# A change to a kernel

A Trainium2 kernel in raw Bass. Each change is traced through the code before it is run; then its result is given, and at the end why.

## The inputs

From the reference program:

~~~python
kernel_name = 'mk_adaln_ffn_d1_seqx_r8_69b75e'
_drawn_inputs = setup_inputs
def setup_inputs(seed: int=0):
    np.random.seed(seed)
    _w = jnp.asarray
    def _rec_inputs():
        import jax
        import jax.numpy as jnp
        _rk = jax.random.key(seed)
        x = -0.000125 + 0.9999 * jax.random.normal(jax.random.fold_in(_rk, 1), (128, 32, 512), jnp.float32)
        _lenS = 32 - jax.random.randint(jax.random.fold_in(_rk, 7), (128,), 0, max(1, 32 // 4) + 1, jnp.int32)
        _lenS2 = 32 - jax.random.randint(jax.random.fold_in(_rk, 8), (128,), 0, max(1, 32 // 4) + 1, jnp.int32)
        itok_B_0_7 = jax.random.randint(jax.random.fold_in(_rk, 11), (128,), 0, 8, jnp.int32)
        return (x, itok_B_0_7)
    x, itok_B_0_7 = _rec_inputs()
    def _L0_cond_setup():
        import jax, jax.numpy as jnp
        import numpy as np
        TOP_K = 2
        LANG_BIAS = 5.0
        SCALING = 32.0 / 16.0
        LANGUAGE_PAD_ID = -1
        key = jax.random.key(seed)
        ks = jax.random.split(key, 6)
        B, T, D, O, E, R = (4, 256, 512, 512, 8, 16)
        x = jax.random.normal(ks[0], (B, T, D), dtype=jnp.float32)
        language_ids = jax.random.randint(ks[1], (B,), 0, E).astype(jnp.int64)
        W = jax.random.normal(ks[2], (O, D), dtype=jnp.float32) * (1.0 / np.sqrt(D))
        Wr = jax.random.normal(ks[3], (E, D), dtype=jnp.float32) * (1.0 / np.sqrt(D))
        A = jax.random.normal(ks[4], (E, R, D), dtype=jnp.float32) * (1.0 / np.sqrt(D))
        Bm = jax.random.normal(ks[5], (O, R), dtype=jnp.float32) * 0.0
        Bm = jnp.broadcast_to(Bm, (E, O, R)) + jax.random.normal(ks[5], (E, O, R), dtype=jnp.float32) * 0.02
        return {'x': x, 'language_ids': language_ids, 'W': W, 'Wr': Wr, 'A': A, 'B': Bm}
    _L0_cond_all = _L0_cond_setup()
    _L0_cond_in = {k: v for k, v in _L0_cond_all.items() if k in ('W', 'Wr', 'A', 'B')}
    del _L0_cond_all
    def _L0_ffn_setup():
        import jax, jax.numpy as jnp
        import numpy as np
        D_IN, D_OUT = (512, 512)
        B, S = (2, 256)
        key = jax.random.key(seed)
        kx, kw = jax.random.split(key)
        x = jax.random.normal(kx, (B, S, D_IN), dtype=jnp.float32)
        w = jax.random.normal(kw, (D_IN, D_OUT), dtype=jnp.float32)
        sign = jnp.where(w >= 0, 1.0, -1.0).astype(jnp.float32)
        scale = jnp.abs(w).mean().astype(jnp.float32)
        return {'x': x, 'sign': sign, 'scale': scale}
    _L0_ffn_all = _L0_ffn_setup()
    _L0_ffn_in = {k: v for k, v in _L0_ffn_all.items() if k in ('sign', 'scale')}
    del _L0_ffn_all
    return {'x': x, 'itok_B_0_7': itok_B_0_7, 'L0_cond_W': _L0_cond_in['W'], 'L0_cond_Wr': _L0_cond_in['Wr'], 'L0_cond_A': _L0_cond_in['A'], 'L0_cond_B': _L0_cond_in['B'], 'L0_ffn_sign': _L0_ffn_in['sign'], 'L0_ffn_scale': _L0_ffn_in['scale']}
def setup_inputs(seed=0):
    import zlib
    import numpy as np
    out = dict(_drawn_inputs(seed))
    spreads = {}
    factors = {'L0_cond_Wr': 3.679}
    for name, (base, spread) in spreads.items():
        noise = np.random.default_rng([zlib.crc32(name.encode()), seed]).standard_normal(out[name].shape)
        drawn = base * np.exp(spread * noise) if base else spread * noise
        out[name] = jnp.asarray(drawn.astype(out[name].dtype))
    for name, factor in factors.items():
        out[name] = (out[name] * factor).astype(out[name].dtype)
    return out
~~~

## The kernel

This version passes the check below.

~~~python
import concourse.bass as bass
from concourse import mybir
from contextlib import ExitStack
FP32 = mybir.dt.float32
BF16 = mybir.dt.bfloat16
FP32R = mybir.dt.float32r
INT32 = mybir.dt.int32
UINT32 = mybir.dt.uint32
ALU = mybir.AluOpType
ACT = mybir.ActivationFunctionType
P = 128
Q = 32
LANG_BIAS = 5.0
SCALING = 32.0 / 16.0
def adaln_ffn_kernel(nc: bass.Bass, x, lang_ids, W, Wr, A, B, sign, scale, out):
    BATCH, TILES, D = x.shape
    O = W.shape[0]
    E, R = A.shape[0], A.shape[1]
    ER = E * R
    NQ = P // Q
    KC = D // P
    OC = O // P
    HEAD = E + ER
    WIDE = HEAD + D
    Y0 = D // 2
    BANKS = ((0, 0, HEAD + Y0), (1, HEAD + Y0, WIDE))
    assert BATCH == P and ER == P and D % (NQ * Q) == 0 and HEAD + Y0 <= 512 and O == KC * P
    WARM_UPS = 19
    HALF = D // 2
    EARLY = 1
    RING = 4
    x_load = x.rearrange("(g b) t (i c) -> i b t g c", b=Q, i=NQ)
    w_load = W.rearrange("(j p) d -> p j d", p=P)
    sign_load = sign.rearrange("(j p) n -> p j n", p=P)
    a_load = A.rearrange("e r d -> (e r) d").rearrange("(g b) (i c) -> i b g c", b=Q, i=NQ)
    wr_load = Wr.rearrange("e (i c) -> i e c", i=NQ)
    b_load = B.rearrange("e (j p) r -> j p e r", p=P)
    ctx = ExitStack()
    with ctx:
        def sb(name, shape, dt=FP32):
            return ctx.enter_context(nc.sbuf_tensor(name, shape, dt))
        def sem(name):
            return ctx.enter_context(nc.semaphore(name))
        w_in = sb("w_in", [P, OC, D])
        sign_in = sb("sign_in", [P, OC, D])
        a_in = sb("a_in", [P, NQ, P])
        wr_in = sb("wr_in", [P, P])
        at = sb("at", [P, NQ, KC, Q])
        wrt = sb("wrt", [P, KC, Q])
        b_in = sb("b_in", [P, OC, E, R])
        id_rows = sb("id_rows", [P, Q], INT32)
        ids_in = sb("ids_in", [P, Q], INT32)
        scale_rows = sb("scale_rows", [P, 1])
        scale_spread = sb("scale_spread", [P, Q])
        scale_in = sb("scale_in", [P, Q])
        w_hi = sb("w_hi", [P, OC, KC, NQ, Q], FP32R)
        w_lo = sb("w_lo", [P, OC, KC, NQ, Q], FP32R)
        sign_hi = sb("sign_hi", [P, OC, D], FP32R)
        sign_lo = sb("sign_lo", [P, OC, D], FP32R)
        b_hi = sb("b_hi", [P, OC, E, R], FP32R)
        b_lo = sb("b_lo", [P, OC, E, R], FP32R)
        wide_hi = sb("wide_hi", [P, KC, WIDE], FP32R)
        wide_lo = sb("wide_lo", [P, KC, WIDE], FP32R)
        m_full = sb("m_full", [P, KC, D])
        b2_hi = sb("b2_hi", [P, D], FP32R)
        b2_lo = sb("b2_lo", [P, D], FP32R)
        ident = sb("ident", [P, P])
        eye = sb("eye", [P, KC, D])
        expert_no_int = sb("expert_no_int", [P, E], INT32)
        expert_no = sb("expert_no", [P, E])
        lang = sb("lang", [P, 1])
        bias = sb("bias", [P, E])
        sp = sb("sp", [P, 12])
        exp_neg = sb("exp_neg", [P, 1])
        ln_one = sb("ln_one", [P, 1])
        x_in = [sb(f"x_in{n}", [P, NQ, P]) for n in range(RING)]
        xt = [sb(f"xt{n}", [P, NQ, KC, Q]) for n in range(RING)]
        xt_hi = [sb(f"xt_hi{n}", [P, KC, P], FP32R) for n in range(RING)]
        xt_lo = [sb(f"xt_lo{n}", [P, KC, P], FP32R) for n in range(RING)]
        logits = sb("logits", [P, E])
        top = sb("top", [P, 8])
        top_at = sb("top_at", [P, 8], UINT32)
        top_no = sb("top_no", [P, 2])
        e2 = sb("e2", [P, 1])
        denom = sb("denom", [P, 1])
        rdenom = sb("rdenom", [P, 1])
        second = sb("second", [P, E])
        gate = sb("gate", [P, E])
        h_gated = [sb(f"h_gated{n}", [P, ER]) for n in range(RING)]
        h_moved = [sb(f"h_moved{n}", [P, NQ, Q]) for n in range(RING)]
        ht = sb("ht", [ER, NQ, Q])
        ht_hi = sb("ht_hi", [ER, P], FP32R)
        ht_lo = sb("ht_lo", [ER, P], FP32R)
        y = [sb(f"y{n}", [P, D]) for n in range(RING)]
        pair = [[ctx.enter_context(nc.psum_tensor(f"pair{n}{k}", [P, 512], FP32)) for k in range(2)]
                for n in range(RING)]
        p_b2 = pair[3][0]
        p_m = [pair[1][0], pair[1][1], pair[2][0], pair[2][1]]
        p_ht = {TILES - 3: pair[(TILES - 1) % RING][1], TILES - 2: pair[(TILES - 4) % RING][0],
                TILES - 1: pair[(TILES - 4) % RING][1]}
        a_loaded = sem("a_loaded")
        wr_loaded = sem("wr_loaded")
        w_loaded = [sem(f"w_loaded{j}") for j in range(OC)]
        sign_loaded = [sem(f"sign_loaded{j}") for j in range(OC)]
        b_loaded = sem("b_loaded")
        scale_loaded = sem("scale_loaded")
        ids_loaded = sem("ids_loaded")
        zeroed = sem("zeroed")
        ident_made = sem("ident_made")
        eye_made = sem("eye_made")
        experts_numbered = sem("experts_numbered")
        vec_done = sem("vec_done")
        rows_zeroed = sem("rows_zeroed")
        ids_turned = sem("ids_turned")
        ids_cast = sem("ids_cast")
        bias_made = sem("bias_made")
        exp_neg_made = sem("exp_neg_made")
        neg_abs_made = sem("neg_abs_made")
        ln_one_made = sem("ln_one_made")
        softplus_made = sem("softplus_made")
        wr_zeroed = sem("wr_zeroed")
        head_turned = sem("head_turned")
        head_hi_made = sem("head_hi_made")
        head_lo_made = sem("head_lo_made")
        first_half_made = sem("first_half_made")
        first_sign_made = sem("first_sign_made")
        w_hi_made = sem("w_hi_made")
        early_sign_hi_made = sem("early_sign_hi_made")
        sign_hi_made = sem("sign_hi_made")
        w_lo_made = sem("w_lo_made")
        sign_lo_made = sem("sign_lo_made")
        b_hi_made = sem("b_hi_made")
        b_lo_made = sem("b_lo_made")
        m_summed = sem("m_summed")
        m_full_made = sem("m_full_made")
        m_hi_made = sem("m_hi_made")
        m_lo_made = sem("m_lo_made")
        m_lo_second_made = sem("m_lo_second_made")
        b2_summed = sem("b2_summed")
        b2_hi_made = sem("b2_hi_made")
        b2_lo_made = sem("b2_lo_made")
        x_loaded = [sem(f"x_loaded{n}") for n in range(RING)]
        y_stored = [sem(f"y_stored{n}") for n in range(RING)]
        xt_made = sem("xt_made")
        xt_hi_made = sem("xt_hi_made")
        xt_lo_made = sem("xt_lo_made")
        head_ready = sem("head_ready")
        wide_done = sem("wide_done")
        logits_made = sem("logits_made")
        top_made = sem("top_made")
        top_at_made = sem("top_at_made")
        top_no_made = sem("top_no_made")
        e2_made = sem("e2_made")
        denom_made = sem("denom_made")
        rdenom_made = sem("rdenom_made")
        second_made = sem("second_made")
        gate_made = sem("gate_made")
        h_gated_made = sem("h_gated_made")
        h_arrived = [sem(f"h_arrived{n}") for n in range(RING)]
        ht_made = sem("ht_made")
        ht_turned = sem("ht_turned")
        ht_hi_made = sem("ht_hi_made")
        ht_lo_made = sem("ht_lo_made")
        y_summed = sem("y_summed")
        y_copied = sem("y_copied")
        y_first_copied = sem("y_first_copied")
        last_summed = sem("last_summed")
        last_copied = sem("last_copied")
        last_stored = sem("last_stored")
        block = ctx.enter_context(nc.Block())
        def slot(r, d=0):
            return (r + d) % RING
        def turn(q, r, d=0):
            return q + (r + d) // RING
        LEAD = 2
        LAG = 3
        LATE = TILES - 3
        FIRST = LAG + RING
        LOOPS = (TILES - LEAD - RING - FIRST) // RING
        AFTER = FIRST + RING * LOOPS
        def steps(eng, step, end=TILES + LAG):
            for s in range(FIRST):
                step(s // RING, s % RING, s)
            with eng.Fori(1, 1 + LOOPS) as q:
                for r in range(FIRST - RING, FIRST):
                    step(q, r, None)
            for s in range(AFTER, end):
                step(s // RING, s % RING, s)
        def has(s, d):
            return s is None or 0 <= s + d < TILES
        @block.sync
        def _(sp_eng):
            def load(q, r, t):
                for i in range(NQ):
                    sp_eng.dma_start(x_in[r % RING][Q * i:Q * i + Q, :, :], x_load[i, :, t, :, :])\
                        .then_inc(x_loaded[r % RING], 16)
            def store(q, r, d):
                sp_eng.wait_ge(y_copied, RING * q + r + d + 1)
                sp_eng.dma_start(out[:, RING * q + r + d, :], y[slot(r, d)][:, :])\
                    .then_inc(y_stored[slot(r, d)], 16)
            def store_last():
                n = (TILES - 1) % RING
                sp_eng.wait_ge(last_copied, 1)
                sp_eng.dma_start(out[:, TILES - 1, 0:Y0], y[n][:, 0:Y0]).then_inc(last_stored, 16)
            for j in range(OC):
                sp_eng.dma_start(w_in[:, j, :], w_load[:, j, :]).then_inc(w_loaded[j], 16)
                if j == 1:
                    sp_eng.wait_ge(rows_zeroed, 2)
                    sp_eng.dma_start(scale_rows[0:P:Q, :], scale.partition_broadcast(NQ)).then_inc(scale_loaded, 16)
            sp_eng.dma_start(sign_in[:, OC - 1, :], sign_load[:, OC - 1, :]).then_inc(sign_loaded[OC - 1], 16)
            load(0, 0, 0)
            for i in range(NQ):
                sp_eng.dma_start(a_in[Q * i:Q * i + Q, :, :], a_load[i, :, :, :]).then_inc(a_loaded, 16)
            for j in range(OC):
                sp_eng.dma_start(b_in[:, j, :, :], b_load[j, :, :, :]).then_inc(b_loaded, 16)
            for t in range(1, RING):
                load(0, t, t)
            for t in range(RING, RING + 2):
                sp_eng.wait_ge(xt_made, t - RING + 1)
                load(1, t - RING, t)
            def move_h(q, r, d):
                n = slot(r, d)
                sp_eng.wait_ge(h_gated_made, RING * q + r + d + 1)
                for i in range(NQ):
                    sp_eng.dma_start(h_moved[n][Q * i:Q * i + Q, :, :], h_gated[n][:, Q * i:Q * i + Q])\
                        .then_inc(h_arrived[n], 16)
            def turnover(q, r, s):
                if s is None or 0 <= s - LEAD - 1 < LATE:
                    move_h(q, r, -LEAD - 1)
                if s is None or s >= LAG + LEAD:
                    store(q, r, -LAG - LEAD)
            for s in range(LAG + LEAD):
                turnover(s // RING, s % RING, s)
            loops = (LATE - LAG) // RING
            with sp_eng.Fori(1, 1 + loops) as q:
                for r in range(LAG + LEAD - RING, LAG + LEAD):
                    turnover(q, r, None)
            for s in range(LAG + LEAD + RING * loops, TILES + LAG + LEAD - 1):
                turnover(s // RING, s % RING, s)
            store_last()
            sp_eng.wait_ge(last_stored, 16)
            for n in range(RING):
                sp_eng.wait_ge(y_stored[n], 16 * len(range(n, TILES, RING)))
        @block.gpsimd
        def _(pool):
            nc.gpsimd.iota(expert_no_int[:, :], [[1, E]], base=0, channel_multiplier=0)\
                .then_inc(experts_numbered, 1)
            pool.wait_ge(zeroed, 2)
            nc.gpsimd.affine_select(out=ident[:, :], in_=ident[:, :], compare_op=ALU.not_equal, fill=1.0,
                                    base=0, pattern=[[-1, P]], channel_multiplier=1).then_inc(ident_made, 1)
            for j in range(KC):
                part = eye[:, j, :].rearrange("p (i k a) -> p i k a", i=NQ, k=KC)[:, :, j, :]
                nc.gpsimd.affine_select(out=part, in_=part, compare_op=ALU.not_equal, fill=1.0, base=0,
                                        pattern=[[-Q, NQ], [-1, Q]], channel_multiplier=1)\
                    .then_inc(eye_made, 1)
            for j in range(OC):
                if j < EARLY:
                    pool.wait_ge(early_sign_hi_made, j + 1)
                else:
                    pool.wait_ge(sign_hi_made, j - EARLY + 1)
                nc.gpsimd.tensor_tensor(sign_lo[:, j, :], sign_in[:, j, :], sign_hi[:, j, :].bitcast(FP32),
                                        ALU.subtract).then_inc(sign_lo_made, 1)
            def low_x(q, r, d):
                pool.wait_ge(xt_hi_made, RING * q + r + d + 1)
                n = slot(r, d)
                nc.gpsimd.tensor_tensor(xt_lo[n][:, :, :].rearrange("p j (g b) -> p g j b", g=NQ),
                                        xt[n][:, :, :, :],
                                        xt_hi[n][:, :, :].bitcast(FP32).rearrange("p j (g b) -> p g j b", g=NQ),
                                        ALU.subtract).then_inc(xt_lo_made, 1)
            low_x(0, 0, 0)
            pool.wait_ge(ids_turned, 1)
            pool.wait_ge(experts_numbered, 1)
            nc.gpsimd.tensor_copy(expert_no[:, :], expert_no_int[:, :]).then_inc(ids_cast, 1)
            nc.gpsimd.tensor_copy(lang[:, :], ids_in[:, 0:1]).then_inc(ids_cast, 1)
            pool.wait_ge(ids_cast, 2)
            nc.gpsimd.tensor_scalar(bias[:, :], expert_no[:, :], lang[:, 0:1], LANG_BIAS,
                                    ALU.is_equal, ALU.mult).then_inc(bias_made, 1)
            pool.wait_ge(m_hi_made, 2)
            nc.gpsimd.tensor_tensor(wide_lo[:, 1, HEAD:WIDE], m_full[:, 1, :],
                                    wide_hi[:, 1, HEAD:WIDE].bitcast(FP32), ALU.subtract)\
                .then_inc(m_lo_second_made, 1)
            low_x(0, 1, 0)
            def step(q, r, s):
                if has(s, LEAD):
                    low_x(q, r, LEAD)
            steps(pool, step)
        @block.scalar
        def _(act):
            for j in range(OC - 1):
                act.dma_start(sign_in[:, j, :], sign_load[:, j, :]).then_inc(sign_loaded[j], 16)
            nc.scalar.preload_act_table_set("natural_log_exp_and_others")
            for j in range(OC):
                act.wait_ge(w_loaded[j], 16)
                w_parts = w_in[:, j, :].rearrange("p (i k a) -> p k i a", i=NQ, k=KC)
                if j == 0:
                    nc.scalar.activation(w_hi[:, 0, 0:2, :, :], w_parts[:, 0:2, :, :], ACT.Copy)\
                        .then_inc(first_half_made, 1)
                    nc.scalar.activation(w_hi[:, 0, 2:KC, :, :], w_parts[:, 2:KC, :, :], ACT.Copy)\
                        .then_inc(w_hi_made, 1)
                else:
                    nc.scalar.activation(w_hi[:, j, :, :, :], w_parts, ACT.Copy).then_inc(w_hi_made, 1)
                if j >= EARLY:
                    act.wait_ge(sign_loaded[j], 16)
                    nc.scalar.activation(sign_hi[:, j, :], sign_in[:, j, :], ACT.Copy).then_inc(sign_hi_made, 1)
                if j == 2:
                    act.wait_ge(neg_abs_made, 1)
                    nc.scalar.activation(exp_neg[:, :], sp[:, 0:1], ACT.Exp).then_inc(exp_neg_made, 1)
                    act.wait_ge(exp_neg_made, 1)
                    nc.scalar.activation(ln_one[:, :], exp_neg[:, :], ACT.Ln, bias=1.0).then_inc(ln_one_made, 1)
            def high_x(q, r, d, first=False):
                n = slot(r, d)
                act.wait_ge(xt_made, RING * q + r + d + 1)
                if not first:
                    act.wait_ge(wide_done, RING * q + r + d + 1 - RING)
                nc.scalar.activation(xt_hi[n][:, :, :].rearrange("p j (g b) -> p g j b", g=NQ),
                                     xt[n][:, :, :, :], ACT.Copy).then_inc(xt_hi_made, 1)
            act.wait_ge(wr_zeroed, 1)
            act.wait_ge(rows_zeroed, 1)
            for i in range(NQ):
                act.dma_start(wr_in[Q * i:Q * i + E, :], wr_load[i, :, :]).then_inc(wr_loaded, 16)
            act.dma_start(id_rows[0:P:Q, :], lang_ids.rearrange("(g b) -> g b", g=NQ)).then_inc(ids_loaded, 16)
            high_x(0, 0, 0, first=True)
            act.wait_ge(b_loaded, 16 * OC)
            nc.scalar.activation(b_hi[:, :, :, :], b_in[:, :, :, :],
                                 ACT.Copy).then_inc(b_hi_made, 1)
            act.wait_ge(head_turned, 1)
            nc.scalar.activation(wide_hi[:, :, E:HEAD].rearrange("p j (g b) -> p g j b", g=NQ), at[:, :, :, :],
                                 ACT.Copy).then_inc(head_hi_made, 1)
            act.wait_ge(head_turned, 2)
            nc.scalar.activation(wide_hi[:, :, 0:E], wrt[:, :, 0:E], ACT.Copy).then_inc(head_hi_made, 1)
            for k in range(KC):
                act.wait_ge(m_full_made, k + 1)
                nc.scalar.activation(wide_hi[:, k, HEAD:WIDE], m_full[:, k, :], ACT.Copy).then_inc(m_hi_made, 1)
            def load(q, r, d):
                n = slot(r, d)
                act.wait_ge(xt_made, RING * q + r + d + 1 - RING)
                for i in range(NQ):
                    act.dma_start(x_in[n][Q * i:Q * i + Q, :, :], x_load[i, :, RING * q + r + d, :, :])\
                        .then_inc(x_loaded[n], 16)
            high_x(0, 1, 0, first=True)
            act.wait_ge(softplus_made, 1)
            act.wait_ge(b2_summed, 1)
            nc.scalar.activation(b2_hi[:, :], p_b2[:, :], ACT.Copy, scale=sp[:, 11:12]).then_inc(b2_hi_made, 1)
            def high_h(done, late):
                if late is None:
                    act.wait_ge(ht_made, done - LAG + 1)
                    nc.scalar.activation(ht_hi[:, :].rearrange("p (b g) -> p g b", g=NQ), ht[:, :, :], ACT.Copy)\
                        .then_inc(ht_hi_made, 1)
                else:
                    act.wait_ge(ht_turned, late - LATE + 1)
                    act.wait_ge(y_summed, late)
                    nc.scalar.activation(ht_hi[:, :], p_ht[late][:, 0:P], ACT.Copy).then_inc(ht_hi_made, 1)
            def step(q, r, s):
                if s is None or 0 <= s - LAG < LATE:
                    high_h(RING * q + r, None)
                if has(s, -1):
                    act.wait_ge(top_made, RING * q + r)
                    nc.scalar.activation(e2[:, :], top[:, 0:1], ACT.Exp, bias=top[:, 1:2], scale=-1.0)\
                        .then_inc(e2_made, 1)
                if s != 0 and has(s, 1 + RING):
                    load(q, r, 1 + RING)
                if s in (TILES - 1, TILES, TILES + 1):
                    high_h(s, s - 2)
                if has(s, -LAG):
                    n = slot(r, -LAG)
                    act.wait_ge(y_summed, RING * q + r - LAG + 1)
                    if s is None or s - LAG >= RING:
                        act.wait_ge(y_stored[n], 16 * turn(q, r, -LAG))
                    if s != TILES - 1 + LAG:
                        nc.scalar.activation(y[n][:, 0:Y0], pair[n][0][:, HEAD:HEAD + Y0], ACT.Copy)\
                            .then_inc(y_first_copied, 1)
                    nc.scalar.activation(y[n][:, Y0:D], pair[n][1][:, 0:D - Y0], ACT.Copy).then_inc(y_copied, 1)
                if has(s, LEAD):
                    high_x(q, r, LEAD, first=(s is not None and s + LEAD < RING))
            steps(act, step)
            act.wait_ge(y_copied, TILES)
            act.dma_start(out[:, TILES - 1, Y0:D], y[(TILES - 1) % RING][:, Y0:D])\
                .then_inc(y_stored[(TILES - 1) % RING], 16)
        @block.vector
        def _(dve):
            chain = [0]
            def link(ins):
                chain[0] += 1
                ins.then_inc(vec_done, 1)
                dve.wait_ge(vec_done, chain[0])
            nc.vector.memset(id_rows[:, :], 0).then_inc(rows_zeroed, 1)
            nc.vector.memset(scale_rows[:, :], 0.0).then_inc(rows_zeroed, 1)
            nc.vector.memset(scale_spread[:, :], 0.0).then_inc(rows_zeroed, 1)
            nc.vector.memset(ident[:, :], 0.0).then_inc(zeroed, 1)
            nc.vector.memset(wr_in[:, :], 0.0).then_inc(wr_zeroed, 1)
            nc.vector.memset(eye[:, :, :], 0.0).then_inc(zeroed, 1)
            def low_w(j):
                dve.wait_ge(w_hi_made, j + 1)
                nc.vector.tensor_tensor(w_lo[:, j, :, :, :],
                                        w_in[:, j, :].rearrange("p (i k a) -> p k i a", i=NQ, k=KC),
                                        w_hi[:, j, :, :, :].bitcast(FP32), ALU.subtract).then_inc(w_lo_made, 1)
            def turn_x(q, r, d, first=False):
                n = slot(r, d)
                dve.wait_ge(x_loaded[n], 16 * NQ * (turn(q, r, d) + 1))
                if not first:
                    dve.wait_ge(xt_lo_made, RING * q + r + d + 1 - RING)
                nc.vector.transpose(xt[n][:, :, :, :].rearrange("p g j b -> p (g j b)"),
                                    x_in[n][:, :, :].rearrange("p g c -> p (g c)")).then_inc(xt_made, 1)
            for j in range(EARLY):
                dve.wait_ge(sign_loaded[j], 16)
                nc.vector.tensor_copy(sign_hi[:, j, 0:HALF], sign_in[:, j, 0:HALF]).then_inc(first_sign_made, 1)
                nc.vector.tensor_copy(sign_hi[:, j, HALF:D], sign_in[:, j, HALF:D]).then_inc(early_sign_hi_made, 1)
                low_w(j)
            low_w(1)
            dve.wait_ge(scale_loaded, 16)
            dve.wait_ge(rows_zeroed, 3)
            link(nc.vector.tensor_scalar(scale_spread[:, :], scale_spread[:, :], scale_rows[:, 0:1], None, ALU.add))
            link(nc.vector.transpose(scale_in[:, :], scale_spread[:, :]))
            nc.vector.tensor_scalar(sp[:, 0:1], scale_in[:, 0:1], -1.0, scale_in[:, 0:1], ALU.mult, ALU.min)\
                .then_inc(neg_abs_made, 1)
            low_w(2)
            dve.wait_ge(exp_neg_made, 1)
            link(nc.vector.tensor_scalar(sp[:, 1:2], exp_neg[:, :], 1.0, None, ALU.add))
            link(nc.vector.tensor_scalar(sp[:, 2:3], sp[:, 1:2], -1.0, None, ALU.add))
            link(nc.vector.tensor_scalar(sp[:, 3:4], sp[:, 2:3], 0.0, sp[:, 2:3], ALU.is_equal, ALU.add))
            link(nc.vector.reciprocal(sp[:, 4:5], sp[:, 3:4]))
            dve.wait_ge(ln_one_made, 1)
            link(nc.vector.tensor_scalar(sp[:, 5:6], sp[:, 2:3], 0.0, ln_one[:, 0:1], ALU.is_equal, ALU.add))
            link(nc.vector.tensor_scalar(sp[:, 6:7], sp[:, 5:6], sp[:, 4:5], exp_neg[:, 0:1], ALU.mult, ALU.mult))
            link(nc.vector.tensor_scalar(sp[:, 10:11], scale_in[:, 0:1], 0.0, sp[:, 6:7], ALU.max, ALU.add))
            nc.vector.tensor_scalar(sp[:, 11:12], sp[:, 10:11], SCALING, None, ALU.mult).then_inc(softplus_made, 1)
            softplus = sp[:, 10:11]
            low_w(3)
            turn_x(0, 0, 0, first=True)
            dve.wait_ge(a_loaded, 16 * NQ)
            nc.vector.transpose(at[:, :, :, :].rearrange("p g j b -> p (g j b)"),
                                a_in[:, :, :].rearrange("p g c -> p (g c)")).then_inc(head_turned, 1)
            dve.wait_ge(wr_loaded, 16 * NQ)
            nc.vector.transpose(wrt[:, :, :].rearrange("p j b -> p (j b)"), wr_in[:, :]).then_inc(head_turned, 1)
            dve.wait_ge(ids_loaded, 16)
            nc.vector.transpose(ids_in[:, :], id_rows[:, :]).then_inc(ids_turned, 1)
            dve.wait_ge(eye_made, KC)
            def fold(k):
                dve.wait_ge(m_summed, k + 1)
                nc.vector.scalar_tensor_tensor(m_full[:, k, :], p_m[k][:, :], softplus, eye[:, k, :],
                                               ALU.mult, ALU.add).then_inc(m_full_made, 1)
            def low_m(k):
                dve.wait_ge(m_hi_made, k + 1)
                nc.vector.tensor_tensor(wide_lo[:, k, HEAD:WIDE], m_full[:, k, :],
                                        wide_hi[:, k, HEAD:WIDE].bitcast(FP32), ALU.subtract).then_inc(m_lo_made, 1)
            fold(0)
            dve.wait_ge(b_hi_made, 1)
            nc.vector.tensor_tensor(b_lo[:, :, :, :], b_in[:, :, :, :],
                                    b_hi[:, :, :, :].bitcast(FP32), ALU.subtract).then_inc(b_lo_made, 1)
            dve.wait_ge(head_hi_made, 2)
            nc.vector.tensor_tensor(wide_lo[:, :, 0:E], wrt[:, :, 0:E], wide_hi[:, :, 0:E].bitcast(FP32),
                                    ALU.subtract)
            nc.vector.tensor_tensor(wide_lo[:, :, E:HEAD].rearrange("p j (g b) -> p g j b", g=NQ), at[:, :, :, :],
                                    wide_hi[:, :, E:HEAD].bitcast(FP32).rearrange("p j (g b) -> p g j b", g=NQ),
                                    ALU.subtract).then_inc(head_lo_made, 1)
            fold(1)
            fold(2)
            fold(3)
            turn_x(0, 1, 0, first=True)
            low_m(0)
            low_m(2)
            low_m(3)
            def low_b2():
                dve.wait_ge(b2_hi_made, 1)
                nc.vector.scalar_tensor_tensor(b2_lo[:, :], p_b2[:, :], sp[:, 11:12], b2_hi[:, :].bitcast(FP32),
                                               ALU.mult, ALU.subtract).then_inc(b2_lo_made, 1)
            def low_h(done, late):
                dve.wait_ge(ht_hi_made, done - LAG + 1 if late is None else late + 1)
                if late is None:
                    nc.vector.tensor_tensor(ht_lo[:, :].rearrange("p (b g) -> p g b", g=NQ), ht[:, :, :],
                                            ht_hi[:, :].bitcast(FP32).rearrange("p (b g) -> p g b", g=NQ),
                                            ALU.subtract).then_inc(ht_lo_made, 1)
                else:
                    nc.vector.tensor_tensor(ht_lo[:, :], p_ht[late][:, 0:P], ht_hi[:, :].bitcast(FP32),
                                            ALU.subtract).then_inc(ht_lo_made, 1)
            def turn_h(q, r, s):
                n = slot(r, -LAG)
                dve.wait_ge(h_arrived[n], 16 * NQ * (turn(q, r, -LAG) + 1))
                nc.vector.transpose(ht[:, :, :].rearrange("p g b -> p (g b)"),
                                    h_moved[n][:, :, :].rearrange("p g c -> p (g c)")).then_inc(ht_made, 1)
            def step(q, r, s):
                done = RING * q + r
                n = slot(r, -1)
                if s == 1:
                    dve.wait_ge(bias_made, 1)
                if has(s, -1):
                    dve.wait_ge(head_ready, done)
                    nc.vector.tensor_tensor(logits[:, :], pair[n][0][:, 0:E], bias[:, :], ALU.add)\
                        .then_inc(logits_made, 1)
                    dve.wait_ge(logits_made, done)
                if s is None or 0 <= s - LAG < LATE:
                    turn_h(q, r, s)
                if s == TILES:
                    low_h(done, TILES - 3)
                if has(s, -1):
                    nc.vector.max(top[:, :], logits[:, :]).then_inc(top_made, 1)
                if s is None or 0 <= s - LAG < LATE:
                    low_h(done, None)
                if has(s, -1):
                    dve.wait_ge(top_made, done)
                if has(s, LEAD) and s != 1:
                    turn_x(q, r, LEAD, first=(s is not None and s + LEAD < RING))
                if has(s, -1):
                    nc.vector.max_index(top_at[:, :], top[:, :], logits[:, :]).then_inc(top_at_made, 1)
                if has(s, -1):
                    dve.wait_ge(top_at_made, done)
                    nc.vector.tensor_copy(top_no[:, :], top_at[:, 0:2]).then_inc(top_no_made, 1)
                    dve.wait_ge(e2_made, done)
                    nc.vector.tensor_scalar(denom[:, :], e2[:, :], 1.0, None, ALU.add).then_inc(denom_made, 1)
                    dve.wait_ge(top_no_made, done)
                    nc.vector.tensor_scalar(second[:, :], expert_no[:, :], top_no[:, 1:2], e2[:, 0:1],
                                            ALU.is_equal, ALU.mult).then_inc(second_made, 1)
                    dve.wait_ge(denom_made, done)
                    nc.vector.reciprocal(rdenom[:, :], denom[:, :]).then_inc(rdenom_made, 1)
                    if s == TILES:
                        low_h(done, TILES - 2)
                    dve.wait_ge(second_made, done)
                    nc.vector.scalar_tensor_tensor(gate[:, :], expert_no[:, :], top_no[:, 0:1], second[:, :],
                                                   ALU.is_equal, ALU.add).then_inc(gate_made, 1)
                    dve.wait_ge(rdenom_made, done)
                    dve.wait_ge(gate_made, done)
                    nc.vector.scalar_tensor_tensor(
                        h_gated[n][:, :].rearrange("p (e r) -> p e r", e=E),
                        pair[n][0][:, E:HEAD].rearrange("p (e r) -> p e r", e=E), rdenom[:, 0:1],
                        gate[:, :].unsqueeze(2).to_broadcast([P, E, R]), ALU.mult, ALU.mult)\
                        .then_inc(h_gated_made, 1)
                if s == 1:
                    turn_x(q, r, LEAD, first=True)
                    low_b2()
                if s == TILES + 1:
                    low_h(done, TILES - 1)
                if s == TILES - 1 + LAG:
                    n = (TILES - 1) % RING
                    dve.wait_ge(last_summed, 1)
                    dve.wait_ge(y_stored[n], 16 * turn(q, r, -LAG))
                    nc.vector.tensor_copy(y[n][:, 0:Y0], pair[n][0][:, HEAD:HEAD + Y0]).then_inc(last_copied, 1)
            steps(dve, step)
        @block.tensor
        def _(pe):
            def three(out_ap, l_hi, l_lo, r_hi, r_lo, start, stop):
                nc.tensor.matmul(out_ap, l_hi, r_hi, start=start, stop=False, skip_group_check=True)
                nc.tensor.matmul(out_ap, l_hi, r_lo, start=False, stop=False, skip_group_check=True)
                return nc.tensor.matmul(out_ap, l_lo, r_hi, start=False, stop=stop, skip_group_check=True)
            for _ in range(WARM_UPS):
                nc.tensor.matmul(p_b2[:, 0:2 * P], nc.const_aps.tensor(1.0, [P, P], BF16),
                                 nc.const_aps.tensor(1.0, [P, 2 * P], BF16), start=True, stop=True)
            w_cols = lambda part, j, k: part[:, j, k, :, :].rearrange("p i a -> p (i a)")
            def high_high(j):
                pe.wait_ge(w_hi_made, j + 1)
                if j < EARLY:
                    pe.wait_ge(early_sign_hi_made, j + 1)
                else:
                    pe.wait_ge(sign_hi_made, j - EARLY + 1)
                for k in range(KC):
                    nc.tensor.matmul(p_m[k][:, :], w_cols(w_hi, j, k), sign_hi[:, j, :], start=(j == 0), stop=False,
                                     skip_group_check=True)
            def low_high(j):
                pe.wait_ge(w_lo_made, j + 1)
                for k in range(KC):
                    nc.tensor.matmul(p_m[k][:, :], w_cols(w_lo, j, k), sign_hi[:, j, :], start=False, stop=False,
                                     skip_group_check=True)
            def high_low(j):
                pe.wait_ge(sign_lo_made, j + 1)
                for k in range(KC):
                    nc.tensor.matmul(p_m[k][:, :], w_cols(w_hi, j, k), sign_lo[:, j, :], start=False, stop=False,
                                     skip_group_check=True)
            pe.wait_ge(first_half_made, 1)
            pe.wait_ge(first_sign_made, 1)
            for k in range(KC):
                if k == 2:
                    pe.wait_ge(w_hi_made, 1)
                nc.tensor.matmul(p_m[k][:, 0:HALF], w_cols(w_hi, 0, k), sign_hi[:, 0, 0:HALF], start=True, stop=False,
                                 skip_group_check=True)
            pe.wait_ge(early_sign_hi_made, 1)
            for k in range(KC):
                nc.tensor.matmul(p_m[k][:, HALF:D], w_cols(w_hi, 0, k), sign_hi[:, 0, HALF:D], start=False, stop=False,
                                 skip_group_check=True)
            low_high(0)
            high_high(1)
            high_low(0)
            low_high(1)
            high_low(1)
            high_high(2)
            low_high(2)
            high_low(2)
            pe.wait_ge(w_hi_made, OC)
            pe.wait_ge(sign_hi_made, OC - EARLY)
            pe.wait_ge(w_lo_made, OC)
            pe.wait_ge(sign_lo_made, OC)
            for k in range(KC):
                three(p_m[k][:, :], w_cols(w_hi, OC - 1, k), w_cols(w_lo, OC - 1, k),
                      sign_hi[:, OC - 1, :], sign_lo[:, OC - 1, :], False, True).then_inc(m_summed, 1)
            pe.wait_ge(b_hi_made, 1)
            for j in range(OC):
                for part in (sign_hi, sign_lo):
                    nc.tensor.matmul(p_b2[:, :], b_hi[:, j, :, :].rearrange("p e r -> p (e r)"), part[:, j, :],
                                     start=(j == 0 and part is sign_hi), stop=False, skip_group_check=True)
            pe.wait_ge(b_lo_made, 1)
            for j in range(OC):
                last = nc.tensor.matmul(p_b2[:, :], b_lo[:, j, :, :].rearrange("p e r -> p (e r)"), sign_hi[:, j, :],
                                        start=False, stop=(j == OC - 1), skip_group_check=True)
            last.then_inc(b2_summed, 1)
            def wide(r, chunks, cols, opens=False, signals=False):
                n = slot(r)
                for k in chunks:
                    for l, w in ((xt_hi[n], wide_hi), (xt_hi[n], wide_lo), (xt_lo[n], wide_hi)):
                        for bank, lo, hi in cols:
                            at0 = lo - BANKS[bank][1]
                            last = nc.tensor.matmul(pair[n][bank][:, at0:at0 + hi - lo], l[:, k, :], w[:, k, lo:hi],
                                                    start=(opens and k == 0 and l is xt_hi[n] and w is wide_hi),
                                                    stop=False, skip_group_check=True)
                            if signals and k == KC - 1 and l is xt_lo[n]:
                                last.then_inc((head_ready, wide_done)[bank], 1)
                return last
            def first_tile():
                for l, w in ((xt_hi[0], wide_hi), (xt_lo[0], wide_hi), (xt_hi[0], wide_lo)):
                    if w is wide_hi and l is xt_hi[0]:
                        pe.wait_ge(head_hi_made, 2)
                    elif w is wide_hi:
                        pe.wait_ge(xt_lo_made, 1)
                    else:
                        pe.wait_ge(head_lo_made, 1)
                    for k in range(KC):
                        if w is wide_hi and l is xt_hi[0]:
                            pe.wait_ge(m_hi_made, k + 1)
                        elif w is wide_lo and k == 1:
                            pe.wait_ge(m_lo_second_made, 1)
                        elif w is wide_lo:
                            pe.wait_ge(m_lo_made, (1, 0, 2, 3)[k])
                        for bank, lo, hi in BANKS:
                            last = nc.tensor.matmul(pair[0][bank][:, 0:hi - lo], l[:, k, :], w[:, k, lo:hi],
                                                    start=(k == 0 and w is wide_hi and l is xt_hi[0]), stop=False,
                                                    skip_group_check=True)
                            if w is wide_lo and k == KC - 1:
                                last.then_inc((head_ready, wide_done)[bank], 1)
            def lora(n, banks):
                for l, w, stop in ((ht_hi, b2_hi, False), (ht_hi, b2_lo, False), (ht_lo, b2_hi, True)):
                    for bank in banks:
                        o = pair[n][bank][:, (HEAD, 0)[bank]:(HEAD + Y0, D - Y0)[bank]]
                        last = nc.tensor.matmul(o, l[:, :], w[:, (0, Y0)[bank]:(Y0, D)[bank]],
                                                start=False, stop=stop, skip_group_check=True)
                return last
            def turn_h(tile):
                pe.wait_ge(h_gated_made, tile + 1)
                nc.tensor.transpose(p_ht[tile][:, 0:P], h_gated[tile % RING][:, :], ident[:, :]).then_inc(ht_turned, 1)
            def step(q, r, s):
                done = RING * q + r
                if s == 0:
                    first_tile()
                elif has(s, 0):
                    pe.wait_ge(xt_lo_made, done + 1)
                    if s is None or s >= RING:
                        pe.wait_ge(y_copied, done - RING + 1)
                    if s == RING - 1:
                        pe.wait_ge(b2_lo_made, 1)
                    wide(r, range(KC // 2), BANKS, opens=True)
                if has(s, -LAG):
                    pe.wait_ge(ht_lo_made, done - LAG + 1)
                    lora(slot(r, -LAG), (0, 1)).then_inc(y_summed, 1)
                if s != 0 and has(s, 0):
                    wide(r, range(KC // 2, KC), BANKS, signals=True)
            def finish(s):
                before, r = (s - 1) % RING, s % RING
                first, second = range(KC // 2), range(KC // 2, KC)
                pe.wait_ge(xt_lo_made, s)
                pe.wait_ge(y_first_copied, s - RING)
                wide(before, range(KC - 1), (BANKS[0],), opens=True)
                pe.wait_ge(ht_lo_made, s - 3)
                lora((s - 4) % RING, (0, 1)).then_inc(y_summed, 1)
                wide(before, [KC - 1], (BANKS[0],)).then_inc(head_ready, 1)
                pe.wait_ge(xt_lo_made, s + 1)
                pe.wait_ge(y_first_copied, s - RING + 1)
                wide(r, range(KC - 1), (BANKS[0],), opens=True)
                pe.wait_ge(ht_lo_made, s - 2)
                lora((s - 3) % RING, (0, 1)).then_inc(y_summed, 1)
                pe.wait_ge(y_copied, s - RING + 1)
                turn_h(s - 2)
                wide(r, [KC - 1], (BANKS[0],)).then_inc(head_ready, 1)
                pe.wait_ge(y_copied, s - RING)
                wide(before, first, (BANKS[1],), opens=True)
                pe.wait_ge(ht_lo_made, s - 1)
                lora((s - 2) % RING, (0, 1)).then_inc(y_summed, 1)
                pe.wait_ge(y_copied, s - 2)
                turn_h(s - 1)
                wide(before, second, (BANKS[1],))
                wide(r, first, (BANKS[1],), opens=True)
                pe.wait_ge(ht_lo_made, s)
                lora(before, (0, 1)).then_inc(y_summed, 1)
                turn_h(s)
                wide(r, second, (BANKS[1],))
                pe.wait_ge(ht_lo_made, s + 1)
                lora(r, (0,)).then_inc(last_summed, 1)
                lora(r, (1,)).then_inc(y_summed, 1)
            pe.wait_ge(ident_made, 1)
            steps(pe, step, TILES - 2)
            finish(TILES - 1)
_INS = ['x', 'itok_B_0_7', 'L0_cond_W', 'L0_cond_Wr', 'L0_cond_A', 'L0_cond_B', 'L0_ffn_sign', 'L0_ffn_scale']
def kernel(**inputs):
    import numpy as _np
    import concourse.bacc as _bacc
    from concourse import mybir as _mybir
    from concourse.bass_utils import run_bass_kernel_spmd as _run
    nc = _bacc.Bacc("TRN2", target_bir_lowering=False, num_devices=1)
    arrays, args = {}, []
    for name in _INS:
        a = _np.ascontiguousarray(inputs[name])
        if a.ndim == 0:
            a = a.reshape(1)
        arrays[f"in_{name}"] = a
        args.append(nc.dram_tensor(f"in_{name}", a.shape, _mybir.dt.from_np(a.dtype), kind="ExternalInput").ap())
    x = inputs['x']
    args.append(nc.dram_tensor("out", x.shape, _mybir.dt.from_np(_np.dtype("float32")), kind="ExternalOutput").ap())
    adaln_ffn_kernel(nc, *args)
    r = _run(nc, [arrays], core_ids=[0])
    return r.results[0]["out"]
~~~

## The check

Each version is built for the chip and then run in the instruction-level simulator with its race detector on. The run must end, and the outputs must be finite and agree with the reference within bounds. A version can fail by a data race, a semaphore race, a deadlock, NaN or inf, wrong values, a read of memory that it has not written, or a refusal by the build. The simulator fills memory that was never written with NaN and refuses most reads of bytes that still belong to an earlier tile.

## Change 1, to the kernel above

~~~diff
--- before.py
+++ after.py
@@ -91,6 +91,8 @@
         ht = sb("ht", [ER, NQ, Q])
         ht_hi = sb("ht_hi", [ER, P], FP32R)
         ht_lo = sb("ht_lo", [ER, P], FP32R)
+        ht_hi_last = sb("ht_hi_last", [ER, P], FP32R)
+        ht_lo_last = sb("ht_lo_last", [ER, P], FP32R)
         y = [sb(f"y{n}", [P, D]) for n in range(RING)]
         pair = [[ctx.enter_context(nc.psum_tensor(f"pair{n}{k}", [P, 512], FP32)) for k in range(2)]
                 for n in range(RING)]
@@ -279,8 +281,11 @@
             nc.gpsimd.tensor_tensor(wide_lo[:, 1, HEAD:WIDE], m_full[:, 1, :],
                                     wide_hi[:, 1, HEAD:WIDE].bitcast(FP32), ALU.subtract)\
                 .then_inc(m_lo_second_made, 1)
+            pool.wait_ge(m_lo_made, KC - 1)
             low_x(0, 1, 0)
             def step(q, r, s):
+                if s == 0:
+                    pool.wait_ge(gate_made, 1)
                 if has(s, LEAD):
                     low_x(q, r, LEAD)
             steps(pool, step)
@@ -348,8 +353,11 @@
                         .then_inc(ht_hi_made, 1)
                 else:
                     act.wait_ge(ht_turned, late - LATE + 1)
-                    act.wait_ge(y_summed, late)
-                    nc.scalar.activation(ht_hi[:, :], p_ht[late][:, 0:P], ACT.Copy).then_inc(ht_hi_made, 1)
+                    if late == TILES - 1:
+                        nc.scalar.activation(ht_hi_last[:, :], p_ht[late][:, 0:P], ACT.Copy).then_inc(ht_hi_made, 1)
+                    else:
+                        act.wait_ge(y_summed, late)
+                        nc.scalar.activation(ht_hi[:, :], p_ht[late][:, 0:P], ACT.Copy).then_inc(ht_hi_made, 1)
             def step(q, r, s):
                 if s is None or 0 <= s - LAG < LATE:
                     high_h(RING * q + r, None)
@@ -366,14 +374,17 @@
                     act.wait_ge(y_summed, RING * q + r - LAG + 1)
                     if s is None or s - LAG >= RING:
                         act.wait_ge(y_stored[n], 16 * turn(q, r, -LAG))
-                    if s != TILES - 1 + LAG:
+                    if s == TILES - 1 + LAG:
+                        nc.scalar.activation(y[n][:, Y0 + P:D], pair[n][1][:, P:D - Y0], ACT.Copy).then_inc(y_copied, 1)
+                    else:
                         nc.scalar.activation(y[n][:, 0:Y0], pair[n][0][:, HEAD:HEAD + Y0], ACT.Copy)\
                             .then_inc(y_first_copied, 1)
-                    nc.scalar.activation(y[n][:, Y0:D], pair[n][1][:, 0:D - Y0], ACT.Copy).then_inc(y_copied, 1)
+                        nc.scalar.activation(y[n][:, Y0:D], pair[n][1][:, 0:D - Y0], ACT.Copy).then_inc(y_copied, 1)
                 if has(s, LEAD):
                     high_x(q, r, LEAD, first=(s is not None and s + LEAD < RING))
             steps(act, step)
             act.wait_ge(y_copied, TILES)
+            act.wait_ge(last_copied, 2)
             act.dma_start(out[:, TILES - 1, Y0:D], y[(TILES - 1) % RING][:, Y0:D])\
                 .then_inc(y_stored[(TILES - 1) % RING], 16)
         @block.vector
@@ -470,6 +481,9 @@
                     nc.vector.tensor_tensor(ht_lo[:, :].rearrange("p (b g) -> p g b", g=NQ), ht[:, :, :],
                                             ht_hi[:, :].bitcast(FP32).rearrange("p (b g) -> p g b", g=NQ),
                                             ALU.subtract).then_inc(ht_lo_made, 1)
+                elif late == TILES - 1:
+                    nc.vector.tensor_tensor(ht_lo_last[:, :], p_ht[late][:, 0:P], ht_hi_last[:, :].bitcast(FP32),
+                                            ALU.subtract).then_inc(ht_lo_made, 1)
                 else:
                     nc.vector.tensor_tensor(ht_lo[:, :], p_ht[late][:, 0:P], ht_hi[:, :].bitcast(FP32),
                                             ALU.subtract).then_inc(ht_lo_made, 1)
@@ -534,6 +548,8 @@
                     dve.wait_ge(last_summed, 1)
                     dve.wait_ge(y_stored[n], 16 * turn(q, r, -LAG))
                     nc.vector.tensor_copy(y[n][:, 0:Y0], pair[n][0][:, HEAD:HEAD + Y0]).then_inc(last_copied, 1)
+                    dve.wait_ge(y_summed, TILES)
+                    nc.vector.tensor_copy(y[n][:, Y0:Y0 + P], pair[n][1][:, 0:P]).then_inc(last_copied, 1)
             steps(dve, step)
         @block.tensor
         def _(pe):
@@ -600,10 +616,12 @@
                 last = nc.tensor.matmul(p_b2[:, :], b_lo[:, j, :, :].rearrange("p e r -> p (e r)"), sign_hi[:, j, :],
                                         start=False, stop=(j == OC - 1), skip_group_check=True)
             last.then_inc(b2_summed, 1)
-            def wide(r, chunks, cols, opens=False, signals=False):
+            def wide(r, chunks, cols, opens=False, signals=False, low_after_high=False):
                 n = slot(r)
                 for k in chunks:
                     for l, w in ((xt_hi[n], wide_hi), (xt_hi[n], wide_lo), (xt_lo[n], wide_hi)):
+                        if low_after_high and k == 0 and l is xt_lo[n]:
+                            pe.wait_ge(xt_lo_made, r + 1)
                         for bank, lo, hi in cols:
                             at0 = lo - BANKS[bank][1]
                             last = nc.tensor.matmul(pair[n][bank][:, at0:at0 + hi - lo], l[:, k, :], w[:, k, lo:hi],
@@ -633,8 +651,8 @@
                                                     skip_group_check=True)
                             if w is wide_lo and k == KC - 1:
                                 last.then_inc((head_ready, wide_done)[bank], 1)
-            def lora(n, banks):
-                for l, w, stop in ((ht_hi, b2_hi, False), (ht_hi, b2_lo, False), (ht_lo, b2_hi, True)):
+            def lora(n, banks, h_hi=ht_hi, h_lo=ht_lo):
+                for l, w, stop in ((h_hi, b2_hi, False), (h_hi, b2_lo, False), (h_lo, b2_hi, True)):
                     for bank in banks:
                         o = pair[n][bank][:, (HEAD, 0)[bank]:(HEAD + Y0, D - Y0)[bank]]
                         last = nc.tensor.matmul(o, l[:, :], w[:, (0, Y0)[bank]:(Y0, D)[bank]],
@@ -648,12 +666,15 @@
                 if s == 0:
                     first_tile()
                 elif has(s, 0):
-                    pe.wait_ge(xt_lo_made, done + 1)
+                    if s == 1:
+                        pe.wait_ge(xt_hi_made, 2)
+                    else:
+                        pe.wait_ge(xt_lo_made, done + 1)
                     if s is None or s >= RING:
                         pe.wait_ge(y_copied, done - RING + 1)
                     if s == RING - 1:
                         pe.wait_ge(b2_lo_made, 1)
-                    wide(r, range(KC // 2), BANKS, opens=True)
+                    wide(r, range(KC // 2), BANKS, opens=True, low_after_high=(s == 1))
                 if has(s, -LAG):
                     pe.wait_ge(ht_lo_made, done - LAG + 1)
                     lora(slot(r, -LAG), (0, 1)).then_inc(y_summed, 1)
@@ -684,13 +705,13 @@
                 turn_h(s - 1)
                 wide(before, second, (BANKS[1],))
                 wide(r, first, (BANKS[1],), opens=True)
+                turn_h(s)
                 pe.wait_ge(ht_lo_made, s)
                 lora(before, (0, 1)).then_inc(y_summed, 1)
-                turn_h(s)
                 wide(r, second, (BANKS[1],))
                 pe.wait_ge(ht_lo_made, s + 1)
-                lora(r, (0,)).then_inc(last_summed, 1)
-                lora(r, (1,)).then_inc(y_summed, 1)
+                lora(r, (0,), ht_hi_last, ht_lo_last).then_inc(last_summed, 1)
+                lora(r, (1,), ht_hi_last, ht_lo_last).then_inc(y_summed, 1)
             pe.wait_ge(ident_made, 1)
             steps(pe, step, TILES - 2)
             finish(TILES - 1)
~~~

### Trace

1. The diff, hunk by hunk.
 - SBUF: new `ht_hi_last`, `ht_lo_last`, [128,128] FP32R, 512 B per partition each.
 - Pool: `wait_ge(m_lo_made, KC - 1)` before `low_x(0, 1, 0)`; `wait_ge(gate_made, 1)` at its step 0.
 - ACT `high_h`: tile 31 goes to `ht_hi_last` and loses `wait_ge(y_summed, late)`.
 - ACT step 34: only y columns 384:512 are copied, from `pair[3][1]` columns 128:256; the final DMA also waits for `last_copied` 2.
 - DVE `low_h`: tile 31 goes to `ht_lo_last`.
 - DVE step 34: waits for `y_summed` 32, then copies `pair[3][1]` columns 0:128 to y columns 256:384.
 - PE: `wide` gets `low_after_high`; `lora` takes its h operands; step 1 waits for `xt_hi_made` 2 first; `turn_h(s)` moves ahead of `lora(before)`; the last `lora` calls read the new buffers.

2. Constants: TILES=32, D=512, Y0=256, E=8, HEAD=136, WIDE=648, RING=4, LAG=3, LATE=29. Bank 1 of a pair holds 648-392=256 columns, which are y columns 256:512. `p_ht` is {29: pair[3][1], 30: pair[0][0], 31: pair[0][1]}. SBUF growth is 1 KiB on roughly 150 KiB, so space is no issue.

3. Can Pool stall at `pool.wait_ge(m_lo_made, KC - 1)`? DVE increments it in `low_m(0)`, `low_m(2)` and `low_m(3)`, which makes 3. These wait for `m_hi_made`, which ACT raises after `m_full_made`; `fold` waits on PE sums. The one Pool-made half, `m_lo_second_made`, is issued before the wait. `turn_x(0, 1, 0, first=True)` waits only for its load. No cycle: closed.

4. Can Pool stall at `gate_made` 1? DVE makes the gate in its step 1, for tile 0. That needs `bias_made` (earlier on Pool), `head_ready` 1 (`first_tile`, needing `xt_lo_made` 1 and `m_lo_second_made`, both earlier on Pool), and `e2_made` 1. ACT reaches that exponential after its step 0, where `high_x` of tile 2 needs `xt_made` 3. DVE turns tile 2 at its step 0 with `first=True`. Tile 1's low part precedes the new wait, and PE step 1 comes after `head_ready` 1. Nothing before the gate needs tile 2's `xt_lo`. Closed.

5. PE step 1: is `xt_lo[1]` read before it is written? PE waits `xt_hi_made` 2, then runs two products with `xt_hi[1]` at k=0. At `l is xt_lo[n]` with k=0 it meets `pe.wait_ge(xt_lo_made, r + 1)`, which is 2, as r=1. Later k values follow in program order. Does the relaxed wait lose cover over `pair[1]`, which aliases `p_m[0]` and `p_m[1]`? `first_tile` waits for `m_hi_made` up to 4, which follows every `m_full_made`, so the folds have read those banks. All `wide_lo` parts were waited for there too. Closed.

6. `turn_h(31)` earlier: it writes `pair[0][1]`. Tile 28's second half was there; `pe.wait_ge(y_copied, s - 2)` is 29, which covers tile 28's copy and stands ahead of `turn_h(30)`. Its own wait is `h_gated_made` 32. Before that gate, DVE step 32 runs `low_h` for tile 30, needing `ht_hi_made` 31. ACT's `high_h` for tile 30 needs `ht_turned` 2 and `y_summed` 30.
 PE counts for `y_summed`: 27 by step 29, then tiles 27, 28 and 29 in `finish` make 30; `turn_h(30)` follows immediately. Both precede `turn_h(31)`, so no cycle exists. The swapped `lora(before)` waits for `ht_lo_made` 31, which does not need `turn_h(31)`. Closed.

7. Removal of `y_summed` for tile 31: the old wait kept `ht_hi` intact while tile 30's lora read it. ACT now writes `ht_hi_last`, and DVE writes `ht_lo_last` after `ht_hi_made` 32. Neither buffer has an earlier reader. `lora(r, (0,), ht_hi_last, ht_lo_last)` follows `ht_lo_made` 32, which orders both writes. DVE reads bank `pair[0][1]` only after ACT's read, through `ht_hi_made`. PE meanwhile writes pairs 2 and 3. Closed.

8. Last tile's y bytes. DVE writes 0:256 and 256:384, ACT writes 384:512: disjoint and complete. The sync DMA of 0:256 waits `last_copied` 1, raised by DVE's first copy. ACT's DMA waits `y_copied` 32 and `last_copied` 2. Both engines wait for the earlier store on `y_stored[3]`. `y_summed` reaches 32 after tiles 30 and 31. Values and SBUF order hold.

9. PSUM side of the same copies: what separates the two readers of `pair[3][1]`? ACT runs `nc.scalar.activation(y[n][:, Y0 + P:D], pair[n][1][:, P:D - Y0], ACT.Copy)` after `y_summed` 32. DVE runs `nc.vector.tensor_copy(y[n][:, Y0:Y0 + P], pair[n][1][:, 0:P])` after `dve.wait_ge(y_summed, TILES)`, also 32. ACT does not wait for `last_copied` until its later DMA, and DVE does not wait for `y_copied`. Nothing orders them.
 The tensor is [128,512] FP32, exactly one 2 KiB bank, and both reads span all four quadrants. The Trainium skill's PSUM page states that ScalarE and VectorE accesses to one bank and quadrant collide even when both are reads and their columns are disjoint; colliding reads return wrong data.

10. Does DVE's preceding copy of bank 0 keep them apart in time? It starts at `last_summed`, three matmuls before `y_summed`. By the Trainium skill's VectorE table, 256 fp32 values from PSUM cost about (120+256)/0.96, or 390 ns; ACT's 128 columns cost about (172+128)/1.2, or 250 ns. If `y_summed` follows `last_summed` by a few hundred nanoseconds, the DVE read starts while ACT is still reading. Timing gives no separation, and no semaphore does either.

11. Was this pattern already there? Before the change DVE copied `pair[n][0]` and ACT copied `pair[n][1]`, two banks. Elsewhere both engines read one bank only in sequence, for example `p_b2` through `b2_hi_made`, and `p_ht` through `ht_hi_made`. The shared unordered bank is new.

12. Weighing: deadlock, stale operands, byte races and counts all close. One fault remains, the unordered ACT and DVE reads of `pair[3][1]` at the final tile, a PSUM bank conflict. The bytes are disjoint and both accesses are reads, so a detector that needs a write would let it by; that is the remaining doubt. The forecast is a bank conflict reported as a race.

Verdict before the run: it fails with a data race (chance of passing: 42 in 100).

### Result

The version failed with a data race.

~~~text
PsumBankConflict: PSUM bank conflict (core 0): Activation READ(pair31) and the earlier DVE READ(pair31) both use PSUM bank 7, partitions 0-31, and nothing orders them: the earlier instruction is DVE instruction #420 and engine Activation is only synchronized with DVE instructions through #418.
Prior Instruction I-1349 : DVE TensorCopy wait:S[y_summed]>=32 out=[dt.float32@y3_set+256:[[512, 128], [1, 128]]] in=[dt.float32@pair31_set:[[512, 128], [1, 128]]]  update:S[last_copied]++1
Current Instruction I-726 : ACT Activation wait:S[y_stored3]>=112 out=[dt.float32@y3_set+384:[[512, 128], [1, 128]]] in=[dt.float32@pair31_set+128:[[512, 128], [1, 128]], 0, 1, 0] func=ActivationFunctionType.Copy  update:S[y_copied]++1
~~~

## Trying a fix

Step 9 found this fault. Bank 7 is `pair[3][1]`: I-1349 is DVE's read of columns 0:128, and I-726 is ACT's read from column 128. ACT is synchronized with DVE only through #418, short of #420. One read must wait for the other.

~~~diff
--- before.py
+++ after.py
@@ -550,4 +550,5 @@
                     nc.vector.tensor_copy(y[n][:, 0:Y0], pair[n][0][:, HEAD:HEAD + Y0]).then_inc(last_copied, 1)
                     dve.wait_ge(y_summed, TILES)
+                    dve.wait_ge(y_copied, TILES)
                     nc.vector.tensor_copy(y[n][:, Y0:Y0 + P], pair[n][1][:, 0:P]).then_inc(last_copied, 1)
             steps(dve, step)
~~~

`y_copied` reaches 32 only when ACT's step 34 copy completes, so DVE's read of `pair[3][1]` then follows ACT's. ACT raises it before waiting for `last_copied` 2, and that copy needs only `y_summed` 32 and `y_stored[3]` 112, so no cycle forms. DVE's bank 0 copy stays ahead of the new wait. The two bank 1 reads lose their overlap, while the split remains. The conflict appeared at the final tile, which leaves little room for a hidden second fault. Chance of passing: 94 in 100.

The patched version passed the check.

The run confirms that one wait on `y_copied` orders the two reads, with no deadlock and no second fault reported; the patched version was not run on a chip. It cures the fault and keeps every line of the change. It gives up the overlap of DVE's second copy with ACT's copy, which is what that split offered. The retained `dve.wait_ge(y_summed, TILES)` is now redundant, since ACT raises `y_copied` to 32 only after that wait. The same order could be made the other way round, with ACT's step 34 copy waiting for `last_copied` 2; that was not run.

## Why change 1 failed

The rule that decides the case is on the Trainium skill's PSUM page, and the message applies it: ScalarE and VectorE may not use one bank and quadrant at once, two reads at disjoint columns included. Before the change the banks protected these lines, as DVE took `pair[n][0]` and ACT `pair[n][1]`.

A run on a chip could go wrong too, if the two reads overlap: the page measured that pairing, with the streams overlapping, raising `PSUM_COLLISION`, and colliding readers mostly got wrong data. This kernel on a chip is not run.

The trace in hindsight. Step 9 decided it, and it holds: the same wait on both engines orders neither read against the other.

The doubt in step 12, that a detector might need a write, is settled: the message names READ against READ. The overlap argued in step 10 from cycle formulas was not measured; the message needs only the missing order. The pass of the patched version is consistent with steps 3 to 8, since that version keeps the Pool waits, the split wait of tile 1 (`low_after_high`), the earlier `turn_h(s)`, the `ht_hi_last` path and the three-part copy of the last tile.

To carry over. When ScalarE and VectorE both access PSUM, as when an evacuation is split between them, check that the two accesses lie in different banks (or quadrants) or that a semaphore orders the two accesses; disjoint columns and read-only use do not suffice.
